# A change to a kernel

A Trainium2 kernel in raw Bass. Each change is traced through the code before it is run; then its result is given, and at the end why.

## The inputs

From the reference program:

~~~python
kernel_name = 'mk_seq_postln_d1_jaxref_r4_817bd3'
~~~

The reference program's inputs, by name, type and shape:

~~~text
L0_attn_x: float32 [4, 2048, 256]
L0_attn_in_proj_w: float32 [1024, 256]
L0_attn_in_proj_b: float32 [1024]
L0_attn_conv_w: float32 [512, 4]
L0_attn_conv_b: float32 [512]
L0_attn_A_log: float32 [16, 512]
L0_attn_D: float32 [512]
L0_attn_x_proj_w: float32 [96, 512]
L0_attn_dt_proj_w: float32 [512, 64]
L0_attn_dt_proj_b: float32 [512]
L0_attn_out_proj_w: float32 [256, 512]
L0_attn_out_proj_b: float32 [256]
L0_ffn_gate_w: float32 [256, 16]
L0_ffn_gate_b: float32 [16]
L0_ffn_shared_wg: float32 [256, 128]
L0_ffn_shared_wu: float32 [256, 128]
L0_ffn_shared_wd: float32 [128, 256]
L0_ffn_experts_wg: float32 [16, 256, 128]
L0_ffn_experts_wu: float32 [16, 256, 128]
L0_ffn_experts_wd: float32 [16, 128, 256]
~~~

## The kernel

This version passes the check below. Parts that the changes do not touch are left out, as marked.

~~~python
from contextlib import ExitStack
import concourse.bass as bass
from concourse import mybir
F32 = mybir.dt.float32
BF16 = mybir.dt.bfloat16
U32 = mybir.dt.uint32
ALU = mybir.AluOpType
ACT = mybir.ActivationFunctionType
P = 128
T = 512
NB, L, DM = 4, 2048, 256
NW = L // T
UNITS = NB * NW
DI = 512
CH = DI // P
KT = DM // P
# ... lines 17 to 20 left out
TT = T // P
EPS = 1e-5
NE = 16
# ... lines 24 to 34 left out
SLOTS = 4
# ... lines 36 to 38 left out
ND, NF = KINDS.count("d"), KINDS.count("f")
STATE = [KINDS[:j].count("d") if k == "d" else ND + KINDS[:j].count("f") for j, k in enumerate(KINDS)]
def count(unit, per, add):
    j, k = unit
    return per * k + add if isinstance(j, int) and j == 0 else j * (2 * per) + (per * k + add)
def number(unit):
    return count(unit, 1, 0)
# ... lines 46 to 48 left out
def later(unit, n=1):
    return (unit[0], unit[1] + n)
# ... lines 51 to 56 left out
def wait(eng, sem, value):
    if not isinstance(value, int) or value > 0:
        eng.wait_ge(sem, value)
ROWS = UNITS * T
# ... lines 61 to 67 stand in the diff
        def sb(name, shape, dt=F32):
            return self.stack.enter_context(nc.sbuf_tensor(name, shape, dt))
# ... lines 70 to 72 left out
        self.b_gate = self.dt_out[RANK:, DM + P:DM + P + NE]
        self.w_out = sb("w_out", [P, CH, DM])
        self.w_gate = sb("w_gate", [P, KT, NE])
# ... lines 76 to 82 stand in the diff
        self.spread = sb("spread", [P, TT])
        self.shift = self.stats[:, :, 0]
        self.score = sb("score", [P, TT, NE])
        self.top = sb("top", [P, TT, 8])
# ... lines 87 to 92 left out
        self.place_f = sb("place_f", [P, 2, TT])
# ... lines 94 to 101 stand in the diff
    return v.unsqueeze(1).to_broadcast([P, n, NE])
# ... lines 103 to 108 stand in the diff
            return ctx.enter_context(nc.sbuf_tensor(name, shape, dt))
        def psum(name, shape):
            return ctx.enter_context(nc.psum_tensor(name, shape, F32))
        def sem(name):
            return ctx.enter_context(nc.semaphore(name))
# ... lines 114 to 125 left out
        ident = kept.ident
# ... lines 127 to 131 left out
        steps = sb("steps_of", [P, P])
        b_steps = sb("b_steps", [P, NF, TT, P])
        bc_tok = sb("bc_tok", [P, TT, 2 * NS])
        x_rows = sb("x_conv_rows", [P, CH, TT, P])
# ... lines 136 to 145 left out
        x_tok = kept.x_tok
# ... lines 147 to 156 left out
        x1_t = y_gated[:, CH - KT:]
# ... lines 158 to 163 left out
        bias = hc[0:2 * 32 + 1, 0, 0, 0:DM]
        bias_rest = hc[0:2 * 32 + 1, 0, 0, DM:]
        y_ps = psum("y_ps", [P, 2, T])
# ... lines 167 to 178 left out
        ends_in = sem("ends_in")
# ... lines 180 to 188 stand in the diff
        shifts_ready = sem("shifts_ready")
# ... lines 190 to 224 left out
        norm_step = sem("norm_step")
# ... lines 226 to 248 left out
        NEXT = ["x0", "x1", "x2", "x3", "c0", "c1", "c2", "c3", "low", "bc", "d0", "d1", "T0", "T1", "z0", "z1"]
        OWN = ["d2", "d3", "T2", "T3", "r0", "r1", "r2", "r3", "z2", "z3"]
# ... lines 251 to 271 left out
            def has(self, tile):
                return tile in self.tiles
# ... lines 274 to 278 left out
        FIRST = len(NEXT)
# ... lines 280 to 282 left out
        second = Plan(NEXT + OWN, FIRST)
# ... lines 284 to 323 left out
        def whole(eng, unit_program):
# ... lines 325 to 328 left out
            unit_program((0, UNITS - 1), last)
        EARLY = ["w_in", "b_in"]
        SMALL = ["taps", "a_log", "b_conv", "b_dt"]
# ... lines 332 to 337 stand in the diff
        block = ctx.enter_context(nc.Block())
        @block.sync
        def _(sp):
# ... lines 341 to 364 left out
            def load_parts(u):
                n = later(u)
                sp.wait_ge(bc_out, count(n, 16, 16))
                rows = bc_dram[n[1] % 2]
# ... lines 369 to 373 left out
            def unit_program(u, plan):
                nq = (u[1] + 1) % 2
                for i in range(PAIRS):
                    if i == 0 and plan is not last:
                        if plan is not second:
                            sp.wait_ge(gate_ready, count(u, 1, 1))
                        sp.dma_start(x_t[:, nq], d["x_t"][number(later(u))]).then_inc(x_t_in[nq], 16)
# ... lines 381 to 383 left out
# ... lines 384 to 390 stand in the diff
                        emptied_all(sp, plan, u, ["t1"])
                        sp.dma_start(d["x1_t"][number(later(u, -1))], x1_t).then_inc(x1_t_out, 16)
# ... lines 393 to 408 left out
        def _(pool):
# ... lines 410 to 419 left out
            nc.gpsimd.affine_select(out=ident[:], in_=ident[:], compare_op=ALU.not_equal, fill=1.0, base=0,
                                    pattern=[[-1, P]], channel_multiplier=1).then_inc(ident_ready, 1)
            for n, (fill, base) in enumerate(((1.0, 0), (-1.0, 1))):
                wait(pool, steps_ready, n)
                nc.gpsimd.affine_select(out=steps[:], in_=steps[:], compare_op=ALU.not_equal, fill=fill, base=base,
                                        pattern=[[-1, P]], channel_multiplier=1).then_inc(steps_ready, 1)
# ... lines 426 to 429 left out
            nc.gpsimd.iota(kept.place[:], pattern=[[P, 2 * TT]], base=SPARE, channel_multiplier=1).then_inc(routing_made, 1)
# ... lines 431 to 436 stand in the diff
            IDS_AT, CANDIDATES_AT, PLACES_AT, PLACES_SEEN = 46, 53, 58, 61
            def find_candidates(u, plan):
                pool.wait_ge(x1_t_out, count(u, 16, 0))
                emptied_all(pool, plan, u, ["pf"])
                nc.gpsimd.tensor_tensor(kept.candidates.rearrange("p a t e -> p a (t e)"),
# ... lines 442 to 451 stand in the diff
# ... lines 452 to 458 left out
            def make_hc(u, i, e):
# ... lines 460 to 463 left out
                nc.gpsimd.tensor_tensor(hc[:, i % 2, e], h[:, i % SLOTS, e], c_rep[:, i % CS], ALU.mult).then_inc(hc_pool, 1)
            def add_relu(n, c):
                pool.wait_ge(softplus_step, count(n, LOGS, log_step(c, FACTORS - 1)))
                nc.gpsimd.tensor_tensor(dt[:, c], dt[:, c], poly[:, c % 2], ALU.add).then_inc(dt_ready, 1)
# ... lines 468 to 473 stand in the diff
                        pool.wait_ge(route, count(later(u, -1), ROUTE, ROUTE))
                    pu, pi = before(u, i, 1)
                    if on_pool(pi) and not (plan is second and i == 0):
# ... lines 477 to 484 left out
                    if plan is not second and m == PLACES_AT:
                        nc.gpsimd.tensor_copy(kept.place[:], kept.place_f[:]).then_inc(route, 1)
                    if m in ADD_RELU_AT:
                        c = ADD_RELU_AT[m]
                        if c >= 2:
# ... lines 490 to 497 stand in the diff
# ... lines 498 to 504 left out
        def _(act):
# ... lines 506 to 554 left out
            def tile(u, plan, t):
# ... lines 556 to 599 left out
                elif kind == "d":
# ... lines 601 to 609 left out
                    nc.scalar.activation(dt[:, c], work[:, bank], ACT.Relu,
                                         bias=b_dt[:, c:c + 1]).then_inc(emptied[bank], 1)
# ... lines 612 to 614 left out
            def squared(n, g, k):
# ... lines 616 to 622 left out
                if k == 1:
# ... lines 624 to 634 stand in the diff
            def halo_in(n):
                nc.scalar.activation(x_in[:, :, 0:HALO], halo[:, batch(n)], ACT.Copy).then_inc(halo_moved, 1)
            def halo_out(u):
                nc.scalar.activation(halo[:, batch(later(u))], x_in[:, :, T:], ACT.Copy).then_inc(halo_moved, 1)
            def normalise(pu):
                shift = kept.shift
                act.wait_ge(norm_step, count(pu, NORM, NORM))
                for tt in range(TT):
                    one = nc.scalar.activation(shift[:, tt:tt + 1], mean_var[:, tt, 0:1], ACT.Copy, scale=spread[:, tt:tt + 1])
                one.then_inc(shifted, 1)
                act.wait_ge(shifted, count(pu, 2, 1))
                nc.scalar.activation(shift, shift, ACT.Copy, scale=-1.0).then_inc(shifted, 1)
                act.wait_ge(shifted, count(pu, 2, 2))
                for tt in range(TT):
                    nc.scalar.activation(x_tok[:, tt], x_tok[:, tt], ACT.Identity, scale=spread[:, tt:tt + 1],
                                         bias=kept.shift[:, tt:tt + 1]).then_inc(normed, 1)
            def choose(u):
# ... lines 652 to 659 left out
                nc.scalar.activation(kept.chosen[:, :, 0:TT], kept.away.rearrange("p (a t) e -> p a t e", a=2), ACT.Relu,
                                     scale=-1.0, bias=1.0).then_inc(route, 1)
            def weave(u, plan, m):
# ... lines 663 to 676 left out
                if plan.has("c0") and m in (26, 42):
                    half = 0 if m == 26 else 2
# ... lines 679 to 686 stand in the diff
# ... lines 687 to 875 left out
        def _(dve):
# ... lines 877 to 999 left out
            def normalise(pu):
                dve.wait_ge(std_ready, count(pu, 1, 1))
                nc.vector.reciprocal(spread, spread).then_inc(norm_step, 1)
# ... lines 1003 to 1101 left out
            whole(dve, unit_program)
# ... lines 1103 to 1108 stand in the diff
LAST = UNITS - 1
# ... lines 1110 to 1122 left out
def moe(nc, d):
    kept = d["kept"]
    with kept.stack, ExitStack() as ctx:
        def sb(name, shape, dt=F32):
            return ctx.enter_context(nc.sbuf_tensor(name, shape, dt))
        def sem(name):
# ... lines 1129 to 1144 stand in the diff
        silu = sb("silu", [P, 2, T])
        hidden = sb("hidden", [P, 2, T])
        following = kept.following
# ... lines 1148 to 1154 left out
        past = sb("past", [NE, SLOT_TILES])
        owner_f = sb("owner_f", [1, SLOT_TILES])
# ... lines 1157 to 1177 stand in the diff
        turn_ps = banks[:, 2:4]
# ... lines 1179 to 1187 left out
        y_ps = banks[:, 5:7]
        g_ps, u_ps = banks[:, 0:2], banks[:, 2:4]
        d_ps = [banks[:, 4 + 2 * q:6 + 2 * q].rearrange("p a t -> p (a t)").rearrange("p (a f) -> p a f", a=TT) for q in range(2)]
        experts_in = sem("experts_in")
        x_last_in = sem("x_last_in")
        made = sem("moe_constants_made")
        out_made = sem("out_made")
        norm_step = sem("last_norm_step")
# ... lines 1196 to 1200 left out
        route = sem("last_route")
        counted = sem("counted")
# ... lines 1203 to 1208 stand in the diff
        ends_made = sem("ends_made")
# ... lines 1210 to 1216 stand in the diff
        e_silu_ready = sem("e_silu_ready")
        e_hidden_ready = sem("e_hidden_ready")
# ... lines 1219 to 1224 stand in the diff
        silu_ready = sem("silu_ready")
# ... lines 1226 to 1241 stand in the diff
            with eng.Fori(1, BODIES - 1) as r:
                for c in range(BODY):
# ... lines 1244 to 1246 left out
        def tile_no(r, c):
            return r * BODY + c
        block = ctx.enter_context(nc.Block())
        @block.sync
        def _(sp):
            sp.dma_start(x_tok[:], d["x_tok"][LAST]).then_inc(x_last_in, 16)
            sp.dma_start(w_up[:, 0:6], d["w_up"][:, 0:6]).then_inc(experts_in, 16)
            sp.dma_start(w_down[:], d["w_down"]).then_inc(experts_in, 16)
# ... lines 1255 to 1261 stand in the diff
            for reg in pad_regs:
                at = sp.snap(reg, min_val=0, max_val=SPARE - P)
                sp.dma_start(d["x_rows"][bass.ds(at, P)], zeros[:]).then_inc(padded, 16)
            sp.wait_ge(scattered_before, 16 * 2 * TT)
            sp.wait_ge(scattered, 16 * 2 * TT)
            sp.wait_ge(padded, 16 * NE)
            sp.wait_ge(spare_zeroed, 16)
            sp.wait_ge(step, OWNERS_AT)
            row_regs = [sp.alloc_register(f"row{c}") for c in range(2 * BODY)]
# ... lines 1271 to 1339 stand in the diff
            nc.scalar.activation(spread[:], spread[:], ACT.Sqrt).then_inc(std_ready, 1)
            act.wait_ge(turned, 1)
            nc.scalar.activation(x1_t[:, LAST, 0], turn_ps[:, 0], ACT.Copy).then_inc(x1_t_last, 1)
            act.wait_ge(logits_made, 1)
            score = kept.score[:].rearrange("p t e -> p (t e)")
# ... lines 1345 to 1350 stand in the diff
                    act.wait_ge(y_made, tile_no(r, c) - 1)
# ... lines 1352 to 1360 left out
            for k in (SLOT_TILES - 2, SLOT_TILES - 1):
                hidden_t(BODIES - 1, k - (BODIES - 1) * BODY, k)
            def gate(i):
                act.wait_ge(up_ready, i + 1)
# ... lines 1365 to 1378 stand in the diff
                nc.tensor.matmul(o_ps[:, tt], kept.ones[:], kept.b_out[:], start=True, stop=False)
# ... lines 1380 to 1411 left out
            pe.wait_ge(step, 8)
            nc.tensor.matmul(owner_ps, lane_one[0:NE], past[:], start=True, stop=True)
            nc.tensor.matmul(row_ps, jump_of[:], past[:], start=True, stop=True).then_inc(owners_made, 1)
# ... lines 1415 to 1428 stand in the diff
                if k is None or k >= 2:
                    pe.wait_ge(e_hidden_ready, tile_no(r, c) - 1)
                for h in range(KT):
# ... lines 1432 to 1447 left out
            def body(r, k0):
                owners = load_owners(r)
                for c in range(BODY):
                    k = None if k0 is None else k0 + c
                    old = None if k0 is None else k - 2
                    if old is None or old >= 0:
                        turn_hidden(r, c - 2, old)
                    if k is None or k + 1 < SLOT_TILES:
                        if c + 1 < BODY:
                            turn_slots(r, c + 1, None if k is None else k + 1)
                        else:
                            turn_slots(r + 1, 0, None if k is None else k + 1)
                    up_slots(r, c, k, owners[c])
                    if old is None or old >= 0:
                        down_slots(r, c - 2, old, owners[c - 2])
                return owners
# ... lines 1464 to 1472 left out
            def up(i):
# ... lines 1474 to 1476 left out
                for o, at in ((g_ps, 0), (u_ps, IF)):
                    for k in range(KT):
                        one = nc.tensor.matmul(o[:, i % 2], w_up[:, SHARED, k, at:at + IF], x1_t[:, i, k], start=(k == 0), stop=(k == KT - 1))
# ... lines 1480 to 1491 stand in the diff
            for i in range(UNITS):
                if i + 1 < UNITS:
# ... lines 1494 to 1496 left out
        def _(dve):
            AX = mybir.AxisListType.X
# ... lines 1499 to 1518 left out
            for tt in range(TT):
                tok = x_tok[:, tt]
                V.tensor_scalar(tok, tok, mean_var[:, tt, 0:1], spread[:, tt:tt + 1], ALU.subtract, ALU.mult).then_inc(norm_step, 1)
            dve.wait_ge(turned, 2)
            V.tensor_copy(x1_t[:, LAST, 1], turn_ps[:, 1]).then_inc(x1_t_last, 1)
            top, top_at = kept.top, kept.top_at
            dve.wait_ge(exp_ready, 2)
            for tt in range(TT):
                one = V.max(top[:, tt], kept.score[:, tt])
            one.then_inc(route, 1)
            dve.wait_ge(route, 1)
            for tt in range(TT):
                one = V.max_index(top_at[:, tt], top[:, tt], kept.score[:, tt])
# ... lines 1532 to 1543 left out
            V.tensor_copy(following, ahead_ps[:, TT * NE:]).then_inc(ahead_used, 1)
            dve.wait_ge(ahead_used, 2)
            V.tensor_reduce(kept.place_f[:], kept.candidates, AX, ALU.add).then_inc(route, 1)
# ... lines 1547 to 1556 stand in the diff
                done_steps[0] += 1
                dve.wait_ge(step, done_steps[0])
            dve.wait_ge(made, MADE)
# ... lines 1560 to 1574 left out
            done(V.tensor_copy(owner[:, BEHIND:], owner_f[:]))
            done(V.memset(owner[:, 0:BEHIND], 0))
# ... lines 1577 to 1601 stand in the diff
                    dve.wait_ge(e_up, tile_no(r, c) - 3)
                V.tensor_copy(xt[:, c % 4], xt_ps[:, c % 2, 0:DM]).then_inc(xt_ready, 1)
            def gate_hidden(r, c, k):
                dve.wait_ge(e_silu_ready, tile_no(r, c) + 1)
# ... lines 1606 to 1628 stand in the diff
# ... lines 1629 to 1631 left out
                V.tensor_tensor(hidden[:, i % 2], silu[:, i % 2], u_ps[:, i % 2], ALU.mult).then_inc(hidden_ready, 1)
            def mix(i):
# ... lines 1634 to 1671 stand in the diff
# ... lines 1672 to 1700 left out
    d["x_rows"] = nc.dram_tensor("x_rows", (SLOT_ROWS, DM), F32, kind="Internal").ap()
    d["y_rows"] = nc.dram_tensor("y_rows", (SLOT_TILES * P, DM), F32, kind="Internal").ap()
# ... lines 1703 to 1708 left out
~~~

## The check

Each version is built for the chip and then run in the instruction-level simulator with its race detector on. The run must end, and the outputs must be finite and agree with the reference within bounds. A version can fail by a data race, a semaphore race, a deadlock, NaN or inf, wrong values, a read of memory that it has not written, or a refusal by the build. The simulator fills memory that was never written with NaN and refuses most reads of bytes that still belong to an earlier tile. The race detector takes semaphore waits and drains, with what follows from them, as order. Queue order serves between TensorE's matmuls and transposes, except in the row-tile case below; on another engine it does not order a compute instruction's write after an earlier compute instruction's read, whatever the distance. It also counts as data races, when nothing orders them, two engines on one PSUM bank and 32-partition quadrant, reads included; two matmuls from different row tiles of one tiling mode into one bank and quadrant; and two Pool instructions in which different Q7 cores both read or both write the same 16 partitions, the cores being counted from each operand's start partition. A wait on an engine's compute instruction covers its earlier compute instructions. Most reads of SBUF or PSUM bytes last written under another tensor's name are refused, padding included.

## Change 1, to the kernel above

~~~diff
--- before.py
+++ after.py
@@ -61,7 +61,11 @@
 TILES = ROWS // P
 REGION = ROWS + P
 SPARE = NE * REGION
+PLANE = ROWS + P
+HOME, OTHER, SUM = DM, DM + 1, DM + 2
+ROW = DM + 3
 ROUTE = 8
+COLUMNS = 5
 class Kept:
     def __init__(self, nc):
         self.stack = ExitStack()
@@ -76,7 +80,9 @@
         self.ident = sb("ident", [P, P])
         self.tri = sb("tri", [P, P], BF16)
         self.full = sb("full", [P, P], BF16)
-        self.x_tok = sb("x_tok", [P, TT, DM])
+        self.rows = sb("x_tok", [P, TT, ROW])
+        self.x_tok = self.rows[:, :, 0:DM]
+        self.home_steps = sb("home_steps", [P, 2, TT])
         self.y_gated = sb("y_gated", [P, CH, T])
         self.stats = sb("stats", [P, TT, 6])
         self.mean_var = sb("mean_var", [P, TT, 2])
@@ -94,8 +100,6 @@
         self.place = sb("place", [P, 2, TT], U32)
         self.ahead = sb("ahead", [P, TT + 1, NE])
         self.following = self.ahead[:, TT]
-        self.best = sb("best", [P, 2, TILES])
-        self.slot_f = sb("slot_f", [P, 2, TILES])
 def over_experts(v, n):
     return v.unsqueeze(2).to_broadcast([P, n, NE])
 def over_tiles(v, n):
@@ -103,6 +107,8 @@
 def mamba(nc, d):
     d["kept"] = kept = Kept(nc)
     d["x1_t"] = nc.dram_tensor("x1_t_rows", (UNITS, P, KT, T), F32, kind="Internal").ap()
+    d["x_rows"] = nc.dram_tensor("slot_rows", (SLOT_ROWS, ROW), F32, kind="Internal").ap()
+    d["y_planes"] = nc.dram_tensor("y_planes", (2 * PLANE, DM), F32, kind="Internal").ap()
     bc_dram = nc.dram_tensor("bc_rows", (2, 2 * NS, T), F32, kind="Internal").ap()
     with ExitStack() as ctx:
         def sb(name, shape, dt=F32):
@@ -180,9 +186,9 @@
         x1_t_out = sem("x1_t_out")
         routing_made = sem("routing_made")
         score_ready = sem("score_ready")
-        noted = sem("noted")
         route = sem("route")
         scattered = sem("scattered")
+        columns = sem("columns")
         ident_ready = sem("ident_ready")
         steps_ready = sem("steps_ready")
         zeroed = sem("zeroed")
@@ -332,6 +338,8 @@
         LATER = ["w_dt", "w_out", "b_out", "w_gate", "b_gate"]
         holders = dict(w_in=w_in, w_dt=w_dt, w_out=w_out, b_out=b_out, w_gate=w_gate, b_gate=b_gate, b_in=b_in, taps=taps,
                        b_conv=b_conv, b_dt=b_dt, a_log=a_log)
+        SCATTER_AT = (1, 2, 3, 4, 8, 9, 10, 11)
+        FIRST_AT, SECOND_AT = SCATTER_AT[0] - 1, SCATTER_AT[TT] - 1
         ADD_RELU_AT = {9: 2, 13: 3, 58: 0, 62: 1}
         def log_step(c, k):
             return c // 2 * 2 * FACTORS + 2 * k + c % 2 + 1
@@ -384,7 +392,7 @@
                     nu, ni = after(u, i, 4)
                     if plain(ni) and not (plan is last and nu != u):
                         load_b(nu, ni)
-                    if i == 4 and plan is not second:
+                    if i == SCATTER_AT[-1] // 2 + 1 and plan is not second:
                         sp.wait_ge(scattered, count(u, 16 * 2 * TT, 0))
                         sp.dma_start(x_tok[:], d["x_tok"][number(later(u, -1))]).then_inc(x_tok_in, 16)
                     if i == 16 and plan is not second:
@@ -431,6 +439,10 @@
             pool.wait_ge(routing_made, 4)
             nc.gpsimd.affine_select(out=kept.tri[:], in_=kept.tri[:], compare_op=ALU.is_ge, fill=1.0, base=0,
                                     pattern=[[-1, P]], channel_multiplier=1).then_inc(routing_made, 1)
+            nc.gpsimd.memset(kept.home_steps[:, 0], float(T - PLANE)).then_inc(columns, 1)
+            nc.gpsimd.memset(kept.home_steps[:, 1], float(PLANE)).then_inc(columns, 1)
+            nc.gpsimd.iota(kept.rows[:, :, HOME], pattern=[[P, TT]], base=PLANE - 2 * T, channel_multiplier=1,
+                           allow_small_or_imprecise_dtypes=True).then_inc(columns, 1)
             for held, pattern in ((kept.experts[:], [[1, NE]]), (kept.following, [[REGION, NE]])):
                 nc.gpsimd.iota(held, pattern=pattern, base=0, channel_multiplier=0,
                                allow_small_or_imprecise_dtypes=True).then_inc(routing_made, 1)
@@ -442,10 +454,19 @@
                                         kept.chosen[:, :, 0:TT].rearrange("p a t e -> p a (t e)"),
                                         kept.ahead[:, 0:TT].rearrange("p t e -> p (t e)").unsqueeze(1).to_broadcast([P, 2, TT * NE]),
                                         ALU.mult).then_inc(route, 1)
-            def scatter(n):
-                tt, r = divmod(n, 2)
+            def first_columns(u):
+                wait(pool, columns, count(later(u, -1), COLUMNS, 3))
+                nc.gpsimd.tensor_tensor(kept.rows[:, :, HOME], kept.rows[:, :, HOME], kept.home_steps[:, 0], ALU.add).then_inc(columns, 1)
+                nc.gpsimd.tensor_copy(kept.rows[:, :, OTHER], kept.top[:, :, 1]).then_inc(columns, 1)
+                nc.gpsimd.tensor_tensor(kept.rows[:, :, SUM], kept.top[:, :, 0], kept.top[:, :, 1], ALU.add).then_inc(columns, 1)
+            def second_columns(u):
+                pool.wait_ge(scattered, count(later(u, -1), 16 * 2 * TT, 16 * TT))
+                nc.gpsimd.tensor_tensor(kept.rows[:, :, HOME], kept.rows[:, :, HOME], kept.home_steps[:, 1], ALU.add).then_inc(columns, 1)
+                nc.gpsimd.tensor_copy(kept.rows[:, :, OTHER], kept.top[:, :, 0]).then_inc(columns, 1)
+            def scatter(u, n):
+                r, tt = divmod(n, TT)
                 nc.gpsimd.indirect_dma_start(d["x_rows"], bass.IndirectOffsetOnAxis(kept.place[:, r, tt:tt + 1], 0),
-                                             x_tok[:, tt], None).then_inc(scattered, 16)
+                                             kept.rows[:, tt], None).then_inc(scattered, 16)
             def make_u(u, i, e):
                 n = plain_pairs(i)
                 if e == 0:
@@ -468,6 +489,10 @@
             def unit_program(u, plan):
                 for m in range(ITEMS):
                     i, e = divmod(m, 2)
+                    if plan is not second and m == SCATTER_AT[0]:
+                        pool.wait_ge(columns, count(later(u, -1), COLUMNS, 6))
+                    if plan is not second and m == SCATTER_AT[TT]:
+                        pool.wait_ge(columns, count(later(u, -1), COLUMNS, 8))
                     if plan is not second and m in (IDS_AT, PLACES_AT):
                         pool.wait_ge(route, count(later(u, -1), ROUTE, 2 if m == IDS_AT else 7))
                     if plan is not second and m == PLACES_SEEN:
@@ -490,8 +515,12 @@
                             add_relu(u, c)
                         elif plan is not last:
                             add_relu(later(u), c)
-                    if plan is not second and m < 2 * TT:
-                        scatter(m)
+                    if plan is not second and m == FIRST_AT:
+                        first_columns(u)
+                    if plan is not second and m == SECOND_AT:
+                        second_columns(u)
+                    if plan is not second and m in SCATTER_AT:
+                        scatter(u, SCATTER_AT.index(m))
             for c in range(2):
                 add_relu((0, 0), c)
             for i in range(2):
@@ -624,11 +653,6 @@
                     wait(act, dt_ready, count(n, CH, 2 * g))
                 root, _, _ = ATANH[k - 1]
                 nc.scalar.activation(out[:], square[:], ACT.Square, scale=root, bias=shifts[:, k:k + 1]).then_inc(square_ready, 1)
-            def note(u):
-                at = bass.ds(number(later(u, -1)) * TT, TT)
-                act.wait_ge(route, count(later(u, -1), ROUTE, ROUTE))
-                nc.scalar.activation(kept.slot_f[:, :, at], kept.place_f[:], ACT.Copy).then_inc(noted, 1)
-                nc.scalar.activation(kept.best[:, :, at], kept.top[:, :, 0:2].rearrange("p t r -> p r t"), ACT.Copy).then_inc(noted, 1)
             def root(pu):
                 act.wait_ge(norm_step, count(pu, NORM, 11))
                 nc.scalar.activation(spread, spread, ACT.Sqrt).then_inc(std_ready, 1)
@@ -679,8 +703,6 @@
                     emptied_all(act, plan, u, [f"c{c}" for c in (half, half + 1)])
                     two = x_conv[:, nq, half:half + 2]
                     nc.scalar.activation(two, two, ACT.Silu).then_inc(x_conv_ready, 1)
-                if m == 61 and plan.has("pf"):
-                    note(u)
                 if m == 19 and plan.has("o0"):
                     root(later(u, -1))
                 if plan.has("d2"):
@@ -1103,6 +1125,8 @@
             for c in (CH - 2, CH - 1):
                 make_gated((0, UNITS - 1), c)
 GROUP = 4
+BODY = 2 * GROUP
+PAIR = 2
 SLOT_TILES = 2 * TILES + NE
 SLOT_ROWS = SPARE + NE * P
 SHARED = NE
@@ -1129,16 +1153,15 @@
             return ctx.enter_context(nc.semaphore(name))
         w_up = sb("w_up", [P, NE + 1, KT, 2 * IF])
         w_down = sb("w_down", [P, NE + 1, DM])
-        ident, best, slot_f = kept.ident, kept.best, kept.slot_f
+        ident = kept.ident
         y_gated = kept.y_gated
-        x_tok = sb("x_last", [P, TT, DM])
+        last_rows = sb("x_last", [P, 2, TT, ROW])
+        x_tok = last_rows[:, 0, :, 0:DM]
         stats, mean_var, spread = kept.stats, kept.mean_var, kept.spread
-        twice = sb("twice", [P, P])
-        zeros = sb("zeros", [P, DM])
+        zeros = sb("zeros", [P, ROW])
         steps = sb("steps", [P, TILES])
         tile_seq = sb("tile_seq", [P, SLOT_TILES])
         region_of = sb("region_of", [P, 1])
-        region = sb("region", [P, NE])
         lane_one = sb("lane_one", [P, 1])
         x1_t = sb("x1_t", [P, UNITS, KT, T])
         mixed_rows = sb("mixed_rows", [P, 4, TT, DM])
@@ -1157,21 +1180,19 @@
         row_f = sb("row_f", [1, SLOT_TILES])
         owner = sb("owner", [1, BEHIND + SLOT_TILES], U32)
         row = sb("row", [1, SLOT_TILES + 2 * GROUP], U32)
-        jump = sb("jump", [P, NE])
-        used = sb("used", [P, NE])
-        table = sb("table", [P, TILES, NE])
-        lost = sb("lost", [P, TILES])
-        result = sb("result", [P, 2, TILES], U32)
+        home = sb("home", [P, BODY], U32)
+        weight = sb("weight", [P, BODY])
         moe_mean_var = sb("moe_mean_var", [P, 2, TT, 2])
         moe_stats = sb("moe_stats", [P, 2, TT, 6])
         moe_spread = sb("moe_spread", [P, 2, TT])
+        moe_shift = sb("moe_shift", [P, 2, TT])
         NG = 4
-        gathered = sb("gathered", [P, NG, TT, 2, DM])
-        room = gathered[:].rearrange("p n t r f -> p n (t r f)")
-        x_slots = room[:, 0].rearrange("p (g c f) -> p g c f", g=2, c=GROUP)
-        y_slots = room[:, 1].rearrange("p (g c f) -> p g c f", g=2, c=GROUP)
-        xt = room[:, 2, 0:4 * DM].rearrange("p (a f) -> p a f", a=4)
-        small = room[:, 3].rearrange("p (a f) -> p a f", a=16)
+        gathered = sb("gathered", [P, NG, 2, TT, DM])
+        room = gathered[:].rearrange("p n r t f -> p (n r t f)")
+        y_slots = room[:, 0:BODY * DM].rearrange("p (c f) -> p c f", c=BODY)
+        xt = room[:, BODY * DM:(BODY + 4) * DM].rearrange("p (a f) -> p a f", a=4)
+        small = room[:, (BODY + 4) * DM:(BODY + 8) * DM].rearrange("p (a f) -> p a f", a=8)
+        x_slots = room[:, (BODY + 8) * DM:(BODY + 8) * DM + BODY * ROW].rearrange("p (c f) -> p c f", c=BODY)
         e_silu, e_hidden, e_hidden_t = small[:, 0:2], small[:, 2:4], small[:, 4:6]
         banks = ctx.enter_context(nc.psum_tensor("banks", [P, 8, T], F32))
         o_ps = banks[:, 0:2].rearrange("p a t -> p (a t)").rearrange("p (a f) -> p a f", a=TT)
@@ -1203,6 +1224,8 @@
         ahead_used = sem("ahead_used")
         scattered = sem("last_scattered")
         scattered_before = sem("scattered_before")
+        columns = sem("last_columns")
+        copied = sem("x_last_copied")
         spare_zeroed = sem("spare_zeroed")
         padded = sem("padded")
         following_turned = sem("following_turned")
@@ -1210,7 +1233,7 @@
         owners_made = sem("owners_made")
         step = sem("table_step")
         x1_t_in = [sem(f"x1_t_in{q}") for q in range(4)]
-        x_slots_in = [sem(f"x_slots_in{q}") for q in range(2)]
+        x_slots_in = [sem(f"x_slots_in{q}") for q in range(BODY // PAIR)]
         xt_made = sem("xt_made")
         xt_ready = sem("xt_ready")
         e_up = sem("e_up")
@@ -1219,6 +1242,7 @@
         ht_made = sem("ht_made")
         ht_ready = sem("ht_ready")
         y_made = sem("y_made")
+        homes_ready = sem("homes_ready")
         y_ready = sem("y_ready")
         y_stored = [sem(f"y_stored{q}") for q in range(2)]
         up_ready = sem("up_ready")
@@ -1226,16 +1250,17 @@
         hidden_ready = sem("hidden_ready")
         down_ready = sem("down_ready")
         gathered_in = [sem(f"gathered_in{q}") for q in range(NG)]
+        planes_added = sem("planes_added")
         mixed = sem("mixed")
         norm = sem("moe_norm_step")
         std = sem("moe_std_ready")
+        out_ready = sem("out_ready")
         out_stored = [sem(f"out_stored{q}") for q in range(4)]
-        MOE_NORM = 2 * TT + 3 + TT
+        MOE_NORM = 2 * TT + 3
         MADE = 8
         LAST_NORM = 3 + 2 * TT + 2 + TT
-        BODY = 2 * GROUP
         BODIES = SLOT_TILES // BODY
-        PADS_AT, OWNERS_AT, RESULTS_AT = 1, 13, 27
+        PADS_AT, OWNERS_AT = 1, 13
         def tiles(eng, program):
             for c in range(BODY):
                 program(0, c, c)
@@ -1255,7 +1280,7 @@
             sp.dma_start(w_up[:, 6:], d["w_up"][:, 6:]).then_inc(experts_in, 16)
             sp.wait_ge(made, MADE)
             sp.dma_start(d["x_rows"][SPARE:].rearrange("(s p) f -> p s f", p=P),
-                         zeros[:].unsqueeze(1).to_broadcast([P, NE, DM])).then_inc(spare_zeroed, 16)
+                         zeros[:].unsqueeze(1).to_broadcast([P, NE, ROW])).then_inc(spare_zeroed, 16)
             sp.wait_ge(step, PADS_AT)
             pad_regs = [sp.alloc_register(f"pad{e}") for e in range(NE)]
             sp.load(pad_regs, pad[0:1, 0:NE])
@@ -1271,69 +1296,89 @@
             def rows_of(r):
                 sp.load(row_regs, row[0:1, bass.ds(r * BODY, 2 * BODY)])
                 return [sp.snap(reg, min_val=0, max_val=SLOT_ROWS - P) for reg in row_regs]
-            def load(rows, g):
-                for c in range(GROUP):
-                    sp.dma_start(x_slots[:, g, c], d["x_rows"][bass.ds(rows[g * GROUP + c], P)]).then_inc(x_slots_in[g], 16)
-            def store(r, g):
-                sp.wait_ge(y_ready, r * BODY + (g + 1) * GROUP)
-                sp.dma_start(d["y_slots"][:, bass.ds(r * BODY + g * GROUP, GROUP)], y_slots[:, g]).then_inc(y_stored[g], 16)
-            def body(r, more, begin=False):
+            def load(rows, q):
+                for c in range(q * PAIR, (q + 1) * PAIR):
+                    sp.dma_start(x_slots[:, c], d["x_rows"][bass.ds(rows[c], P)]).then_inc(x_slots_in[q], 16)
+            def body(r, begin=False):
                 rows = rows_of(r)
                 if begin:
-                    load(rows, 0)
-                    load(rows, 1)
-                for g in range(2):
-                    if more:
-                        sp.wait_ge(xt_made, r * BODY + (g + 1) * GROUP)
-                        load(rows[BODY:], g)
-                    store(r, g)
-            body(0, True, True)
+                    for q in range(BODY // PAIR):
+                        load(rows, q)
+                for q in range(BODY // PAIR):
+                    sp.wait_ge(y_ready, r * BODY + (q + 1) * PAIR)
+                    load(rows[BODY:], q)
+            body(0, True)
             with sp.Fori(1, BODIES - 1) as r:
-                body(r, True)
-            body(BODIES - 1, False)
+                body(r)
+            def load_planes(i):
+                if i >= NG:
+                    sp.wait_ge(mixed, i - NG + 1)
+                for r in range(2):
+                    rows = d["y_planes"][r * PLANE + i * T:r * PLANE + (i + 1) * T].rearrange("(t p) f -> p t f", p=P)
+                    sp.dma_start(gathered[:, i % NG, r], rows).then_inc(gathered_in[i % NG], 16)
+            for g in range(2):
+                sp.wait_ge(y_stored[g], 16 * GROUP * BODIES)
+            for i in range(NG):
+                load_planes(i)
             for i in range(UNITS):
-                sp.wait_ge(norm, (i + 1) * MOE_NORM)
+                if i + NG < UNITS:
+                    load_planes(i + NG)
+                sp.wait_ge(out_ready, (i + 1) * TT)
                 sp.dma_start(d["out"][i], mixed_rows[:, i % 4]).then_inc(out_stored[i % 4], 16)
             for q in range(4):
                 sp.wait_ge(out_stored[q], 16 * (UNITS // 4))
         @block.gpsimd
         def _(pool):
-            for tt in range(TT):
-                for r in range(2):
+            def scatter(rows, r, done):
+                for tt in range(TT):
                     nc.gpsimd.indirect_dma_start(d["x_rows"], bass.IndirectOffsetOnAxis(kept.place[:, r, tt:tt + 1], 0),
-                                                 kept.x_tok[:, tt], None).then_inc(scattered_before, 16)
-            nc.gpsimd.memset(zeros[:], 0.0).then_inc(made, 1)
+                                                 rows[:, tt], None).then_inc(done, 16)
+            nc.gpsimd.tensor_tensor(kept.rows[:, :, HOME], kept.rows[:, :, HOME], kept.home_steps[:, 0], ALU.add).then_inc(columns, 1)
+            nc.gpsimd.tensor_copy(kept.rows[:, :, OTHER], kept.top[:, :, 1]).then_inc(columns, 1)
+            nc.gpsimd.tensor_tensor(kept.rows[:, :, SUM], kept.top[:, :, 0], kept.top[:, :, 1], ALU.add).then_inc(columns, 1)
+            pool.wait_ge(columns, 3)
+            scatter(kept.rows, 0, scattered_before)
+            nc.gpsimd.memset(zeros[:, 0:DM], 0.0).then_inc(made, 1)
+            nc.gpsimd.iota(zeros[:, HOME:HOME + 1], pattern=[[0, 1]], base=ROWS, channel_multiplier=1,
+                           allow_small_or_imprecise_dtypes=True).then_inc(made, 1)
+            nc.gpsimd.memset(zeros[:, OTHER:], 1.0).then_inc(made, 1)
             nc.gpsimd.memset(lane_one[:], 1.0).then_inc(made, 1)
             nc.gpsimd.iota(steps[:], pattern=[[P, TILES]], base=0, channel_multiplier=0,
                            allow_small_or_imprecise_dtypes=True).then_inc(made, 1)
+            pool.wait_ge(scattered_before, 16 * TT)
+            nc.gpsimd.tensor_tensor(kept.rows[:, :, HOME], kept.rows[:, :, HOME], kept.home_steps[:, 1], ALU.add).then_inc(columns, 1)
+            nc.gpsimd.tensor_copy(kept.rows[:, :, OTHER], kept.top[:, :, 0]).then_inc(columns, 1)
+            pool.wait_ge(columns, 5)
+            scatter(kept.rows, 1, scattered_before)
             nc.gpsimd.iota(tile_seq[:], pattern=[[1, SLOT_TILES]], base=0, channel_multiplier=0,
-                           allow_small_or_imprecise_dtypes=True).then_inc(made, 1)
-            nc.gpsimd.iota(region[:], pattern=[[REGION, NE]], base=0, channel_multiplier=0,
                            allow_small_or_imprecise_dtypes=True).then_inc(made, 1)
             nc.gpsimd.iota(region_of[:], pattern=[[0, 1]], base=0, channel_multiplier=REGION,
                            allow_small_or_imprecise_dtypes=True).then_inc(made, 1)
-            nc.gpsimd.tensor_tensor(twice[:], ident[:], ident[:], ALU.add).then_inc(made, 1)
             nc.gpsimd.memset(row[:, SLOT_TILES:], 0).then_inc(made, 1)
+            for r in range(2):
+                nc.gpsimd.iota(last_rows[:, r, :, HOME], pattern=[[P, TT]], base=r * PLANE + LAST * T, channel_multiplier=1,
+                               allow_small_or_imprecise_dtypes=True).then_inc(columns, 1)
+            pool.wait_ge(route, 1)
+            for r in range(2):
+                nc.gpsimd.tensor_copy(last_rows[:, r, :, OTHER], kept.top[:, :, 1 - r]).then_inc(columns, 1)
+                nc.gpsimd.tensor_tensor(last_rows[:, r, :, SUM], kept.top[:, :, 0], kept.top[:, :, 1], ALU.add).then_inc(columns, 1)
+            pool.wait_ge(columns, 5 + 2 + 4)
+            pool.wait_ge(copied, 1)
             pool.wait_ge(route, 6)
-            for tt in range(TT):
-                for r in range(2):
-                    nc.gpsimd.indirect_dma_start(d["x_rows"], bass.IndirectOffsetOnAxis(kept.place[:, r, tt:tt + 1], 0),
-                                                 x_tok[:, tt], None).then_inc(scattered, 16)
-            for i in range(LAST):
-                pool.wait_ge(e_up, 4 + 8 * i)
-                wait(pool, x1_t_in[i % 4], 16 * (i // 4))
-                nc.gpsimd.dma_start(x1_t[:, i], d["x1_t"][i]).then_inc(x1_t_in[i % 4], 16)
-            pool.wait_ge(step, RESULTS_AT)
-            for q in range(2):
-                pool.wait_ge(y_stored[q], 16 * BODIES)
-            for t in range(TILES):
-                i, tt = divmod(t, TT)
-                if tt == 0 and i >= 2:
-                    pool.wait_ge(mixed, (i - 1) * 2 * TT)
-                for r in range(2):
-                    nc.gpsimd.indirect_dma_start(
-                        gathered[:, i % NG, tt, r], None, d["y_rows"],
-                        bass.IndirectOffsetOnAxis(result[:, r, t:t + 1], 0)).then_inc(gathered_in[i % NG], 16)
+            for r in range(2):
+                scatter(last_rows[:, r], r, scattered)
+            for k in range(SLOT_TILES):
+                i, early = divmod(k - 4, 8)
+                if early == 0 and 0 <= i < LAST:
+                    wait(pool, x1_t_in[i % 4], 16 * (i // 4))
+                    nc.gpsimd.dma_start(x1_t[:, i], d["x1_t"][i]).then_inc(x1_t_in[i % 4], 16)
+                c = k % BODY
+                pool.wait_ge(y_ready, k + 1)
+                nc.gpsimd.indirect_dma_start(d["y_planes"], bass.IndirectOffsetOnAxis(home[:, c:c + 1], 0),
+                                             y_slots[:, c], None).then_inc(y_stored[c // GROUP], 16)
+            for i in range(UNITS):
+                pool.wait_ge(gathered_in[i % NG], 16 * 2 * (i // NG + 1))
+                nc.gpsimd.tensor_tensor(gathered[:, i % NG, 0], gathered[:, i % NG, 0], gathered[:, i % NG, 1], ALU.add).then_inc(planes_added, 1)
         @block.scalar
         def _(act):
             act.wait_ge(norm_step, 4 + 2 * TT)
@@ -1345,6 +1390,8 @@
             nc.scalar.activation(score, logits_ps, ACT.Exp, scale=-1.0).then_inc(exp_ready, 1)
             act.wait_ge(exp_ready, 1)
             nc.scalar.activation(score, score, ACT.Copy, scale=-1.0, bias=-1.0).then_inc(exp_ready, 1)
+            act.wait_ge(norm_step, LAST_NORM)
+            nc.scalar.activation(last_rows[:, 1, :, 0:DM], x_tok, ACT.Copy).then_inc(copied, 1)
             def hidden_t(r, c, k):
                 act.wait_ge(ht_made, tile_no(r, c) + 1)
                 if k is None or k >= 2:
@@ -1365,14 +1412,23 @@
                 wait(act, hidden_ready, i - 1)
                 nc.scalar.activation(silu[:, i % 2], g_ps[:, i % 2], ACT.Silu).then_inc(silu_ready, 1)
             def root(i):
-                act.wait_ge(norm, i * MOE_NORM + 2 * TT + 2)
+                act.wait_ge(norm, i * MOE_NORM + 2 * TT + 1)
                 nc.scalar.activation(moe_spread[:, i % 2], moe_spread[:, i % 2], ACT.Sqrt).then_inc(std, 1)
+            def normalise(i):
+                q, rows = i % 2, mixed_rows[:, i % 4]
+                act.wait_ge(norm, (i + 1) * MOE_NORM)
+                for tt in range(TT):
+                    nc.scalar.activation(rows[:, tt], rows[:, tt], ACT.Identity, scale=moe_spread[:, q, tt:tt + 1],
+                                         bias=moe_shift[:, q, tt:tt + 1]).then_inc(out_ready, 1)
             gate(0)
             gate(1)
             for i in range(UNITS):
+                root(i)
+                if i > 0:
+                    normalise(i - 1)
                 if i + 2 < UNITS:
                     gate(i + 2)
-                root(i)
+            normalise(LAST)
         @block.tensor
         def _(pe):
             for tt in range(TT):
@@ -1415,14 +1471,13 @@
             pe.wait_ge(experts_in, 48)
             pe.wait_ge(step, OWNERS_AT)
             def turn_slots(r, c, k):
-                group = c // GROUP
-                if c % GROUP == 0:
-                    pe.wait_ge(x_slots_in[group], (r + 1) * (16 * GROUP))
+                if c % PAIR == 0:
+                    pe.wait_ge(x_slots_in[c // PAIR], (r + 1) * (16 * PAIR))
                 if k is None or k >= 2:
                     pe.wait_ge(xt_ready, tile_no(r, c) - 1)
                 for h in range(KT):
                     one = nc.tensor.transpose(xt_ps[:, c % 2, h * P:(h + 1) * P],
-                                              x_slots[:, group, c % GROUP, h * P:(h + 1) * P], ident[:])
+                                              x_slots[:, c, h * P:(h + 1) * P], ident[:])
                 one.then_inc(xt_made, 1)
             def up_slots(r, c, k, e):
                 pe.wait_ge(xt_ready, tile_no(r, c) + 1)
@@ -1480,12 +1535,10 @@
                 one.then_inc(up_ready, 1)
             def down(i):
                 pe.wait_ge(hidden_ready, i + 1)
-                wait(pe, mixed, (i - 1) * 2 * TT)
+                wait(pe, mixed, i - 1)
                 for tt in range(TT):
                     at = slice(tt * P, (tt + 1) * P)
-                    nc.tensor.matmul(d_ps[i % 2][:, tt], hidden[:, i % 2, at], w_down[:, SHARED], start=True, stop=False)
-                    for k in range(KT):
-                        one = nc.tensor.matmul(d_ps[i % 2][:, tt, k * P:(k + 1) * P], x1_t[:, i, k, at], twice[:], start=False, stop=(k == KT - 1))
+                    one = nc.tensor.matmul(d_ps[i % 2][:, tt], hidden[:, i % 2, at], w_down[:, SHARED], start=True, stop=True)
                 one.then_inc(down_ready, 1)
             pe.wait_ge(y_ready, SLOT_TILES)
             up(0)
@@ -1547,10 +1600,7 @@
             dve.wait_ge(route, 5)
             dve.wait_ge(scattered_before, 16 * 2 * TT)
             V.tensor_copy(kept.place[:], kept.place_f[:]).then_inc(route, 1)
-            at = slice(LAST * TT, UNITS * TT)
-            V.tensor_copy(slot_f[:, :, at], kept.place_f[:]).then_inc(route, 1)
-            V.tensor_copy(best[:, :, at], top[:, :, 0:2].rearrange("p t r -> p r t")).then_inc(route, 1)
-            dve.wait_ge(route, 8)
+            dve.wait_ge(route, 6)
             done_steps = [0]
             def done(one):
                 one.then_inc(step, 1)
@@ -1577,25 +1627,6 @@
             done(V.scalar_tensor_tensor(out=row_f[:], in0=tile_seq[0:1], scalar=float(P), in1=row_ps, op0=ALU.mult, op1=ALU.add))
             done(V.tensor_copy(row[:, 0:SLOT_TILES], row_f[:]))
             assert done_steps[0] == OWNERS_AT
-            by_tile = table[:].rearrange("p t e -> p (t e)").rearrange("p (e t) -> p e t", e=NE)
-            done(V.tensor_tensor(used[:], following, region[:], ALU.subtract))
-            done(V.tensor_tensor(by_tile, used[:].unsqueeze(2).to_broadcast([P, NE, TILES]),
-                                 steps[:].unsqueeze(1).to_broadcast([P, NE, TILES]), ALU.is_gt))
-            done(V.tensor_reduce(used[:], by_tile, AX, ALU.add))
-            done(V.tensor_scalar(jump[:], used[:], -float(P), float(REGION), ALU.mult, ALU.add))
-            for r in range(2):
-                done(V.scalar_tensor_tensor(out=table[:], in0=over_experts(slot_f[:, r], TILES), scalar=float(REGION),
-                                            in1=over_tiles(region[:], TILES), op0=ALU.subtract, op1=ALU.is_ge))
-                done(V.tensor_tensor(table[:], table[:], over_tiles(jump[:], TILES), ALU.mult))
-                done(V.tensor_reduce(lost[:], table[:], AX, ALU.add))
-                done(V.tensor_tensor(slot_f[:, r], slot_f[:, r], lost[:], ALU.subtract))
-                if r == 1:
-                    done(V.tensor_copy(result[:], slot_f[:]))
-            assert done_steps[0] == RESULTS_AT - 1
-            done(V.tensor_tensor(lost[:], best[:, 0], best[:, 1], ALU.add))
-            done(V.reciprocal(lost[:], lost[:]))
-            for r in range(2):
-                done(V.tensor_tensor(best[:, r], best[:, r], lost[:], ALU.mult))
             def take_turned(r, c, k):
                 dve.wait_ge(xt_made, tile_no(r, c) + 1)
                 if k is None or k >= 4:
@@ -1606,23 +1637,35 @@
                 if k is None or k >= 2:
                     dve.wait_ge(ht_made, tile_no(r, c) - 1)
                 V.tensor_tensor(e_hidden[:, c % 2], e_silu[:, c % 2], gu_ps[:, c % 2, IF:2 * IF], ALU.mult).then_inc(e_hidden_ready, 1)
-            def take_y(r, c, k):
+            def find_homes(r, c, k):
                 group = c // GROUP if c >= 0 else 1
+                pair = slice(c % BODY, c % BODY + PAIR)
                 dve.wait_ge(y_made, tile_no(r, c) + 1)
                 if c % GROUP == 0 and (k is None or k >= BODY):
-                    dve.wait_ge(y_stored[group], (r if c >= 0 else r - 1) * 16)
-                V.tensor_copy(y_slots[:, group, c % GROUP], y_ps[:, c % 2, 0:DM]).then_inc(y_ready, 1)
+                    dve.wait_ge(y_stored[group], (r if c >= 0 else r - 1) * (16 * GROUP))
+                V.reciprocal(weight[:, pair], x_slots[:, pair, SUM]).then_inc(homes_ready, 1)
+                V.tensor_copy(home[:, pair], x_slots[:, pair, HOME]).then_inc(homes_ready, 1)
+                dve.wait_ge(homes_ready, r * (3 * BODY // PAIR) + 3 * c // PAIR + 1)
+                V.tensor_tensor(weight[:, pair], x_slots[:, pair, OTHER], weight[:, pair], ALU.mult).then_inc(homes_ready, 1)
+            def take_y(r, c, k):
+                dve.wait_ge(y_made, tile_no(r, c) + 1)
+                dve.wait_ge(homes_ready, r * (3 * BODY // PAIR) + 3 * (c // PAIR + 1))
+                V.scalar_tensor_tensor(out=y_slots[:, c % BODY], in0=y_ps[:, c % 2, 0:DM], scalar=weight[:, c % BODY:c % BODY + 1],
+                                       in1=x_slots[:, c % BODY, 0:DM], op0=ALU.mult, op1=ALU.add).then_inc(y_ready, 1)
             def program(r, c, k):
                 if k is None or k + 1 < SLOT_TILES:
                     if c + 1 < BODY:
                         take_turned(r, c + 1, None if k is None else k + 1)
                     else:
                         take_turned(r + 1, 0, None if k is None else k + 1)
+                if c % PAIR == 0 and (k is None or k >= 2):
+                    find_homes(r, c - 2, None if k is None else k - 2)
                 gate_hidden(r, c, k)
                 if k is None or k >= 2:
                     take_y(r, c - 2, None if k is None else k - 2)
             take_turned(0, 0, 0)
             tiles(dve, program)
+            find_homes(BODIES - 1, BODY - PAIR, SLOT_TILES - PAIR)
             for k in (SLOT_TILES - 2, SLOT_TILES - 1):
                 take_y(BODIES - 1, k - (BODIES - 1) * BODY, k)
             def gate_shared(i):
@@ -1634,38 +1677,33 @@
                 q, rows = i % 2, mixed_rows[:, i % 4]
                 at = i * MOE_NORM
                 dve.wait_ge(down_ready, i + 1)
-                dve.wait_ge(gathered_in[i % NG], 16 * 2 * TT * (i // NG + 1))
+                dve.wait_ge(planes_added, i + 1)
                 wait(dve, out_stored[i % 4], 16 * (i // 4))
-                for r in range(2):
-                    wait(dve, mixed, i * 2 * TT + r * TT)
-                    for tt in range(TT):
-                        V.scalar_tensor_tensor(out=rows[:, tt], in0=gathered[:, i % NG, tt, r],
-                                               scalar=best[:, 1 - r, i * TT + tt:i * TT + tt + 1],
-                                               in1=d_ps[q][:, tt] if r == 0 else rows[:, tt],
-                                               op0=ALU.mult, op1=ALU.add).then_inc(mixed, 1)
-                dve.wait_ge(mixed, (i + 1) * 2 * TT)
+                V.tensor_tensor(rows, d_ps[q], gathered[:, i % NG, 0], ALU.add).then_inc(mixed, 1)
+                dve.wait_ge(mixed, i + 1)
                 for tt in range(TT):
                     V.bn_stats(moe_stats[:, q, tt], rows[:, tt]).then_inc(norm, 1)
-                dve.wait_ge(norm, at + TT)
-                V.memset(moe_spread[:, q], EPS).then_inc(norm, 1)
                 for tt in range(TT):
+                    dve.wait_ge(norm, at + tt + 1)
                     V.bn_aggr(moe_mean_var[:, q, tt], moe_stats[:, q, tt]).then_inc(norm, 1)
-                dve.wait_ge(norm, at + 2 * TT + 1)
-                V.tensor_tensor(moe_spread[:, q], moe_spread[:, q], moe_mean_var[:, q, :, 1], ALU.add).then_inc(norm, 1)
-            def normalise(i):
-                q, rows = i % 2, mixed_rows[:, i % 4]
+                dve.wait_ge(norm, at + 2 * TT)
+                wait(dve, out_ready, (i - 1) * TT)
+                V.tensor_scalar(moe_spread[:, q], moe_mean_var[:, q, :, 1], EPS, None, ALU.add).then_inc(norm, 1)
+            def finish(i):
+                q, at = i % 2, i * MOE_NORM
                 dve.wait_ge(std, i + 1)
                 V.reciprocal(moe_spread[:, q], moe_spread[:, q]).then_inc(norm, 1)
-                dve.wait_ge(norm, i * MOE_NORM + 2 * TT + 3)
-                for tt in range(TT):
-                    V.tensor_scalar(rows[:, tt], rows[:, tt], moe_mean_var[:, q, tt, 0:1], moe_spread[:, q, tt:tt + 1],
-                                    ALU.subtract, ALU.mult).then_inc(norm, 1)
+                dve.wait_ge(norm, at + 2 * TT + 2)
+                V.scalar_tensor_tensor(out=moe_shift[:, q], in0=moe_mean_var[:, q, :, 0], scalar=-1.0, in1=moe_spread[:, q],
+                                       op0=ALU.mult, op1=ALU.mult).then_inc(norm, 1)
             gate_shared(0)
             for i in range(UNITS):
                 if i + 1 < UNITS:
                     gate_shared(i + 1)
+                if i > 0:
+                    finish(i - 1)
                 mix(i)
-                normalise(i)
+            finish(LAST)
 def kernel(**inputs):
     import numpy as np
     import concourse.bacc as bacc
~~~

### Trace

1. Hunks in order.
 - Constants: `PLANE` = 8192+128, `HOME, OTHER, SUM` = 256..258, `ROW` = 259, `COLUMNS` = 5.
 - `Kept`: `x_tok` becomes a view of `rows`; `home_steps` is added; `best` and `slot_f` go.
 - DRAM: `x_rows` is 259 wide; `y_planes` is new.
 - Mamba: semaphore `noted` goes, `columns` comes; Pool gains `first_columns` and `second_columns`; scatters move to m = 1-4 and 8-11; the SP reload of `x_tok` moves to i = 6; `note` is removed from Scalar.
 - Moe buffers: `last_rows`, `zeros`, `home`, `weight`, `moe_shift`, a new carving of `room`.
 - Moe SP: pair loads, `load_planes`, `out_ready`.
 - Moe Pool: column writes, row scatters, y scatters, plane adds.
 - Moe Scalar: copy of the last rows, `normalise`.
 - Moe PE: pair waits, one matmul per tt in `down`.
 - Moe Vector: `slot_f`/`best`/`result` work removed, `find_homes`, `take_y`, `mix`, `finish`.

2. HOME arithmetic. The iota gives PLANE-2T+128t+p. Program u=1 scatters a dummy (`kept.place` starts at SPARE): +T-PLANE gives -T, then +PLANE. Program u=2 gives 0 for unit 0, and u=15 gives 13T. Moe adds once more, 14T, and the last unit gets `LAST * T` from its own iota. The numbers agree.

3. Do the column writes overtake the scatters? `second_columns` waits `count(later(u,-1),128,64)`: at u=1 that is 64, four DMAs, the r=0 half. `columns` reaches 3, then 6 at m=1 and 8 at m=8, so u=2 starts with a wait for 8. For the r=1 scatters, the SP reload waits `scattered` at 128·u, and Pool's later wait on `route` 7 follows data from that reload. Ordered.

4. What does `kept.top` hold at u=1, m=0? Route counts start in program u=1 (`IDS_AT` waits for 2 there), so no printed line writes `top` before `first_columns` reads columns 0 and 1 for the dummy. The setup lines that might initialise it are left out. This stays an open risk and is not counted as shown.

5. Carving of `room`: 2048 + 1024 + 1024 + 8·259 = 6168 floats of 8192. `small` has 8 rows of 128 and uses 6. It fits. `last_rows` adds 4192 bytes, while `table` alone returns 4096 and `twice`, `result` and `lost` more. Space is not at issue.

6. Expert loop counts. `homes_ready`: pair number 4r+c/2 gets three increments. For c=-2, `3 * c // PAIR` = -3, so the wait is 12r-2, the reciprocal of that pair; `take_y` at c=-2 or -1 waits 12r. For c=0: 12r+1 and 12r+3. At the end `find_homes(17, 6, 142)` serves tiles 142 and 143. The counts match.

7. Slot reuse. SP loads pair q of body r+1 after `y_ready` 8r+2(q+1), which is after both `take_y` reads and the transposes. Body 0 plus bodies 1..16 load through body 17. `find_homes` at c=0 and c=4 waits `y_stored` 64r, four scatters of 16 per body, so `home`, `weight` and `y_slots` of that group are free. The first read of `x_slots` columns follows `y_made`, which follows PE's `x_slots_in` wait. Closed by those waits.

8. Shared tail. `load_planes` waits both `y_stored` at 16·4·18 = 1152, so every y scatter has landed. The `down` matmuls into two halves of one bank each use `start=True`. The Trainium skill's page on PSUM says the flag clears bits, not data, and nothing accumulates afterwards, so this is harmless. `mixed` now counts one per unit, and PE waits i-1, releasing the buffer of unit i-2. `MOE_NORM` = 11: 4 stats, 4 aggregates, add, reciprocal, shift. `root` waits 9 and `finish` waits 10. Consistent.

9. Pad rows. Unused tiles and partial tiles carry HOME = ROWS+p, so several y scatters write the same spare rows of `y_planes`. Neighbouring tiles have no `y_stored` wait between them; only tiles 8 apart do. The Trainium skill's DMA page says nothing orders such DMAs except completion semaphores. The rows are never read. Unordered writes to equal DRAM bytes are nevertheless present, with at least one wholly unused tile (at most 143 of 144 are needed) and usually several.

10. `kept.top` in moe. Pool reads it for unit 14 in `tensor_copy(kept.rows[:, :, OTHER], kept.top[:, :, 1])`, in the SUM add, and, after `pool.wait_ge(scattered_before, 16 * TT)`, in `tensor_copy(kept.rows[:, :, OTHER], kept.top[:, :, 0])`. Vector overwrites the same bytes for the last unit: `dve.wait_ge(exp_ready, 2)`, then `V.max(top[:, tt], kept.score[:, tt])`. Which wait puts the Pool reads first?

11. Following `exp_ready` back: Scalar's Exp waits `logits_made`, from PE, which follows `x1_t_last`, `turned`, `norm_step` and `x_last_in`. That chain is SP, Vector, Scalar and PE; no printed link in it is a Pool instruction of this block. Vector's printed Pool-related waits, among them `scattered_before` at 128 and `made` at 8, all stand after the `V.max` lines. `columns`, the semaphore the three reads increment, is waited on only by Pool. `pool.wait_ge(route, 1)` orders the later `last_rows` reads after the max, not the earlier reads before it.

12. Could a left-out Vector line before the max order it? Such a line is unchanged by the diff, so it cannot name `columns`. It would have to wait for `made` at 6 or more, or the full `scattered_before`, both of which appear only later in the printed text. In the version before, the reader of `top` was Scalar's `note`, in the previous block, so no such wait was needed. Removing `note` moved that read into this block without an ordering wait. The late read also sits behind four DMA completions.

13. The remaining new accesses hold. `copied` orders the Scalar copy of `last_rows[:, 1]` before its scatter. `planes_added` orders Pool before `mix`. `out_ready` guards `moe_spread` and the stores.

14. Weighing. The unordered pair on `kept.top` follows from the printed lines on any schedule; the overlapping spare-row scatters are a second unordered pair. The possibly unwritten `top` at u=1 would come earlier, but it rests on unseen lines. The forecast is a data race, most likely Pool's read of `kept.top` against Vector's `V.max` in the moe block.

Verdict before the run: it fails with a data race (chance of passing: 14 in 100).

### Result

The version read memory that it had not written, or went out of bounds.

~~~text
RuntimeError: Attempt to read data for sbuf tensor top (id: 19) accessed memory that's uninitialized
~~~

## Trying a fix

Step 4 already names this fault: tensor `top` in the message is `kept.top`, read uninitialised by `first_columns` for the dummy. The repair must initialise columns 0 and 1 before `columns` reaches 3. Steps 10 to 12 name the missing moe wait on the same tensor, supplied here too.

~~~diff
--- before.py
+++ after.py
@@ -440,4 +440,5 @@
             nc.gpsimd.affine_select(out=kept.tri[:], in_=kept.tri[:], compare_op=ALU.is_ge, fill=1.0, base=0,
                                     pattern=[[-1, P]], channel_multiplier=1).then_inc(routing_made, 1)
+            nc.gpsimd.memset(kept.top[:], 1.0)
             nc.gpsimd.memset(kept.home_steps[:, 0], float(T - PLANE)).then_inc(columns, 1)
             nc.gpsimd.memset(kept.home_steps[:, 1], float(PLANE)).then_inc(columns, 1)
@@ -1576,4 +1577,5 @@
             V.tensor_copy(x1_t[:, LAST, 1], turn_ps[:, 1]).then_inc(x1_t_last, 1)
             top, top_at = kept.top, kept.top_at
+            dve.wait_ge(columns, 5)
             dve.wait_ge(exp_ready, 2)
             for tt in range(TT):
~~~

The `memset` precedes three counted Pool instructions, so the wait for `columns` at 3 covers it and no count moves. In moe, `columns` at 5 follows all Pool reads of unit 14's scores, and Pool reaches 5 without Vector; its later increments follow its own wait for 5. The main remaining risk is the overlapping writes to the spare rows of `y_planes`, which the first fault may have hidden. Chance of passing: 62 in 100.

The patched version failed with a data race.

~~~text
RaceCondition: Single-core race (core 0)
WRITE(y_planes) without proper synchronization with prior op WRITE(y_planes) that updates y_stored1 to 48, but this WRITE only waited on y_stored1 >= 0. Both are SDMA packets (numbered per (queue, engine) ring, over the whole run, in the order their producers registered them): prior is packet #143 on SWDGE queue 0 (qPoolDynamic) engine 8; current is packet #148 on SWDGE queue 0 (qPoolDynamic) engine 6: different SDMA engines of one queue, and nothing but a waited semaphore orders packets across engines. Remedy: wait the earlier DMA's semaphore before issuing the later one, or keep every packet [cut]
[cut]
~~~

### A second try, on top of the first

The read of `top` is gone; another fault that it hid now shows, the one of step 9. Each DMA into `y_planes` raises its group's semaphore by 16, so `y_stored1` at 48 is reached by tile 6 in body 0. The later write had waited for `y_stored1` only at 0, so it belongs to a tile before 12. All sixteen pads come from `zeros`, whose HOME is ROWS+p, so any two padded tiles name the same spare rows. The new scatter to `home` set this off; `find_homes` frees buffers only one body apart. The message is cut after its remedy begins. A repair that keeps these spare rows shared must order every pair of writes to them, and across different engines a waited semaphore does. One wait before each scatter, for the scatter just before, orders all by chain, without new rows or wider planes.

~~~diff
--- before.py
+++ after.py
@@ -1376,4 +1376,7 @@
                 c = k % BODY
                 pool.wait_ge(y_ready, k + 1)
+                if k > 0:
+                    j = k - 1
+                    pool.wait_ge(y_stored[j % BODY // GROUP], 16 * (j // BODY * GROUP + j % GROUP + 1))
                 nc.gpsimd.indirect_dma_start(d["y_planes"], bass.IndirectOffsetOnAxis(home[:, c:c + 1], 0),
                                              y_slots[:, c], None).then_inc(y_stored[c // GROUP], 16)
~~~

Tile j is number 4·(j // 8) + j % 4 + 1 of its group, so sixteen times that is its full count; tile 143 would give 1152, the SP total. Every scatter then follows all earlier ones. The new wait depends only on an issued DMA, so it cannot deadlock. It may hold the Pool queue longer. What remains is a fault in the shared tail that the run has not yet reached, such as a wrong value. Chance of passing: 80 in 100.

The patched version passed the check.

The runs confirm both causes: after the initial write the `top` message goes, and after the ordered scatters the whole check passes; nothing was run on a chip. The patch cures the faults for the check, but orders more than needed: scatters to distinct real rows now also queue, giving up their overlap. By the code, separate spare rows for each padded tile would keep it. `dve.wait_ge(columns, 5)` was not tested alone.

## Why change 1 failed

Two rules of the check decide. Most reads of never-written memory are refused, even for dummy rows: `place` and `HOME` had initial values, `top` had none. Before the change its reader, `note`, came only after `ROUTE`.

Second, two DMAs that write the same bytes need something between them that orders them, such as a waited semaphore, equal data or not, since the queue alone orders neither packets across engines nor a later write after an earlier write within one ring. Before the change each expert tile was stored by its index in `d["y_slots"]`, so no two stores met. The `y_stored` wait in `find_homes` was sized to free buffers and does not order every pair of writes to the destinations.

By the code, neither harms a result on a chip (not run): the 1024 dummy rows lie in `x_rows[SPARE:]`, which moe overwrites with `zeros` before any expert load, and the spare rows of `y_planes` are never read.

On a chip. Only the checker objects to this; by the code and the pages no harm to the result on a chip follows (not run).

The trace in hindsight. Step 4 found the place and the order, then closed it as "an open risk and is not counted as shown", and step 14 ranked it below the races. It supposed that an unseen setup line might write `top`. The printed lines argued against that: the removed `note` read `top` only after `act.wait_ge(route, count(later(u, -1), ROUTE, ROUTE))`, so an initial value had no use. The diff initialises `HOME` and `home_steps` for the dummy but adds no write of `top`. Step 2 had already identified the dummy.

Step 9 holds: the second run reported its spare rows once the first fault was gone. Its "only tiles 8 apart do" is loose, since the `y_stored` wait at c = 0 already puts tile 8r after tiles 8r-8 to 8r-5; neighbouring tiles stay unordered. Steps 10 to 12 name a third fault, the `V.max` overwrite in moe. No run shows it, because the first try already added a wait there, which the patched version keeps.

To carry over. When a change moves a read ahead of the routing that produces its data, trace the first, dummy trip and look for an earlier write of each tensor read there, not just of the addresses; where none is printed, weigh the missing write as a likely fault.
